# A change to a kernel

A Trainium2 kernel in raw Bass. Each change is traced through the code before it is run; then its result is given, and at the end why.

## The inputs

The reference program's inputs, by name, type and shape:

~~~text
x: float32 [12500, 64]
src: int32 [200000]
dst: int32 [200000]
edge_attr_64: float32 [200000, 64]
edge_type_8: int32 [200000]
edge_weight: float32 [200000]
node_type_4: int32 [12500]
L0_gnn_W1: float32 [64, 64]
L0_gnn_b1: float32 [64]
L0_gnn_W2: float32 [64, 64]
L0_gnn_b2: float32 [64]
L1_gnn_W1: float32 [64, 128]
L1_gnn_b1: float32 [128]
L1_gnn_W2: float32 [128, 64]
L1_gnn_b2: float32 [64]
L2_gnn_W0: float32 [64, 64]
L2_gnn_att0: float32 [1, 128]
L2_gnn_beta0: float32 [1]
L2_gnn_b0: float32 [64]
L2_gnn_W1: float32 [64, 64]
L2_gnn_att1: float32 [1, 128]
L2_gnn_beta1: float32 [1]
L2_gnn_b1: float32 [64]
L2_gnn_rW1: float32 [64, 64]
L2_gnn_rb1: float32 [64]
L2_gnn_rW2: float32 [64, 64]
L2_gnn_rb2: float32 [64]
L3_gnn_k_lin: float32 [4, 64, 64]
L3_gnn_q_lin: float32 [4, 64, 64]
L3_gnn_v_lin: float32 [4, 64, 64]
L3_gnn_a_lin: float32 [4, 64, 64]
L3_gnn_rel_att: float32 [8, 64, 64]
L3_gnn_rel_msg: float32 [8, 64, 64]
L3_gnn_rel_pri: float32 [8]
L3_gnn_skip: float32 [4]
~~~

## The kernel

This version passes the check below. Parts that the changes do not touch are left out, as marked.

~~~python
from contextlib import ExitStack
import concourse.bass as bass
from concourse import mybir
ALU = mybir.AluOpType
ACT = mybir.ActivationFunctionType
AX = mybir.AxisListType
F32 = mybir.dt.float32
BF16 = mybir.dt.bfloat16
I16 = mybir.dt.int16
I32 = mybir.dt.int32
U32 = mybir.dt.uint32
P = 128
C = 4
GE = P * C
N, E, F = 12500, 200000, 64
NT, NR = 4, 8
FULL = E // GE
STEPS = 8
GROUPS = -(-(FULL + 1) // STEPS) * STEPS
TAIL = E - GE
OVER = (FULL + 1) * GE - E
WIN = -(-N // P)
ND = -(-(N + P) // P) * P
OFF_IDLE = N
# ... lines 25 to 30 stand in the diff
CHUNKS = N // CH
BIG = 2.0 ** 99
LN_EPS = 1e-5
SM_EPS = 1e-16
COS_EPS2 = 1e-16
SLOPE = 0.2
def build(nc, io, out):
    with ExitStack() as ctx:
# ... lines 39 to 49 left out
            phase_sems.clear()
        def dram(name, shape, dt=F32):
            return nc.dram_tensor(name, shape, dt).ap()
        x1_d, x2_d, x3_d, h1_d, h2_d = (dram(f"{n}_d", (N, F)) for n in ("x1", "x2", "x3", "h1", "h2"))
        src_d = dram("src_d", (GROUPS + 1, P, C), I32)
        rel_d = dram("rel_d", (GROUPS + 1, P, C), I32)
# ... lines 56 to 62 stand in the diff
        stat_d = dram("stat_d", (ND, 3 * 4), BF16)
        stash_d = dram("stash_d", (GROUPS + 1, P, C * (F + 2)))
        reltab_d = dram("reltab_d", (NR * N, 2 * F))
        trash_d = dram("trash_d", (P, C * (F + 2)))
        acc = sb("acc", [P, ND])
        top = sb("top", [P, ND])
        iota16 = sb("iota16", [P, ND], I16)
        dstf = sb("dstf", [P, GROUPS * C + C])
        gate = sb("gate", [P, GROUPS * C + C])
        logit = sb("logit", [P, GROUPS * C + C])
        ecos = sb("ecos", [P, GROUPS * C + C])
        ident = sb("ident", [P, P])
        work = sb("work", [P, 5440])
        rows = [sb(f"rows{k}", [P, C, 2 * F]) for k in range(RING)]
        pay = [sb(f"pay{k}", [P, C, F + 1]) for k in range(RING)]
        dwin = [sb(f"dwin{k}", [P, 3 * (F + 2)], BF16) for k in range(RING)]
        idx = [sb(f"idx{k}", [P, C], I32) for k in range(RING)]
# ... lines 80 to 83 left out
        onehot = [work[:, k * 512:(k + 1) * 512].rearrange("p (c n) -> p c n", c=C) for k in range(RING)]
        turned = [work[:, 2048 + k * 256:2048 + (k + 1) * 256].bitcast(BF16) for k in range(RING)]
        block_ = [work[:, 3072 + k * 256:3072 + (k + 1) * 256].bitcast(BF16) for k in range(RING)]
# ... lines 87 to 103 left out
        def grouped(x):
            return x[0:FULL * GE].rearrange("(g p c) -> p g c", p=P, c=C)
        def tail(x):
            return x[TAIL:E].rearrange("(p c) -> p c", c=C)
        loaded, made, stored, sched = (sem(n) for n in ("loaded", "made", "prep_stored", "sched_stored"))
        acted, pooled, summed = sem("prep_acted"), sem("prep_pooled"), sem("steps_summed")
        cols = C * GROUPS
        raw_i = [top[:, k * 2048:k * 2048 + cols].bitcast(I32) for k in range(4)]
        raw_f = [acc[:, k * 2048:k * 2048 + cols] for k in range(6)]
        QP = GROUPS // 4
        spans = top[0:QP, 8192:8192 + 2048].bitcast(I32).rearrange("p (g e) -> p g e", g=4)
        spansf = acc[0:QP, 10240:10240 + 2048].rearrange("p (g e) -> p g e", g=4)
        lo, hi, nwin = small[0:QP, 0:4], small[0:QP, 4:8], small[0:QP, 8:12]
# ... lines 117 to 123 stand in the diff
        ones = small[:, 40:41]
        prod64 = work[0:64, 3072:3136]
        sg = wts[:, wcols["skip"][0]:wcols["beta"][1]]
        rel_made, windows_made, counts_made, total_made = (sem(n) for n in ("rel_made", "windows_made", "counts_made", "total_made"))
        with nc.Block() as block:
            loads = []
            @block.sync
            def _(sp):
                def load(dst, src):
                    loads.append(1)
                    sp.dma_start(dst, src).then_inc(loaded, 16)
                for k, name in enumerate(("dst", "src", "edge_weight", "edge_type_8")):
                    t = raw_i[k] if name != "edge_weight" else raw_f[5]
                    load(t[:, 0:C * FULL].rearrange("p (g c) -> p g c", c=C), grouped(io[name]))
                    for g in range(FULL, GROUPS):
                        load(t[:, C * g:C * g + C], tail(io[name]))
                full4 = FULL // 4
                load(spans[0:full4, :, :], io["dst"][0:full4 * 4 * GE].rearrange("(p g e) -> p g e", g=4, e=GE))
                for g in range(full4 * 4, GROUPS):
                    a = min(g * GE, TAIL)
                    load(spans[g // 4:g // 4 + 1, g % 4, :], io["dst"][a:a + GE].rearrange("(p e) -> p e", p=1))
                sp.wait_ge(pooled, 1)
                for name, key, k in (("W01", "L0_gnn_W1", 64), ("W02", "L0_gnn_W2", 64), ("W12", "L1_gnn_W2", 128),
                                     ("R1", "L2_gnn_rW1", 64), ("R2", "L2_gnn_rW2", 64)):
                    load(wt(name, k), io[key])
                load(wts[0:64, wcols["W11"][0]:wcols["W11"][1]], io["L1_gnn_W1"])
                load(wts[64:128, wcols["W11"][0]:wcols["W11"][1]], io["L1_gnn_W1"])
# ... lines 151 to 158 left out
                for t in range(NT):
                    a = wcols["skip"][0] + t // 2
                    load(wts[64 * (t % 2):64 * (t % 2) + 64, a:a + 1], io["L3_gnn_skip"][t:t + 1].partition_broadcast(64))
                for i, key in enumerate(("L2_gnn_beta0", "L2_gnn_beta1")):
                    a = wcols["beta"][0] + i
                    load(wts[:, a:a + 1], io[key].partition_broadcast(P))
                for name, key in (("b02", "L0_gnn_b2"), ("b12", "L1_gnn_b2"), ("bg0", "L2_gnn_b0"), ("bg1", "L2_gnn_b1"),
                                  ("rb2", "L2_gnn_rb2")):
                    load(bs(name), io[key].partition_broadcast(P))
                for name, key in (("att0", "L2_gnn_att0"), ("att1", "L2_gnn_att1")):
                    load(bs(name, 64), io[key].rearrange("a b -> (a b)").partition_broadcast(64))
                for name, key, k in (("b01", "L0_gnn_b1", 64), ("b11", "L1_gnn_b1", 128), ("rb1", "L2_gnn_rb1", 64)):
                    load(bs(name, k), io[key].rearrange("(a b) -> a b", b=1))
                sp.wait_ge(rel_made, 1)
                sp.dma_start(src_d[0:GROUPS].rearrange("g p c -> p g c"), raw_i[1].rearrange("p (g c) -> p g c", c=C)).then_inc(stored, 16)
                sp.dma_start(rel_d[0:GROUPS].rearrange("g p c -> p g c"), raw_i[2].rearrange("p (g c) -> p g c", c=C)).then_inc(stored, 16)
                sp.wait_ge(pooled, 2)
                sp.dma_start(iota_d.rearrange("(p a) b -> p (a b)", p=P), iota_i).then_inc(stored, 16)
                for d in (src_d, rel_d):
                    sp.dma_start(d[GROUPS], zero_i[:, 0:C]).then_inc(stored, 16)
                sp.dma_start(sched_d.rearrange("(p a) b -> p a b", p=P), idle).then_inc(stored, 16)
                sp.dma_start(dsttab_d[N:ND, :].rearrange("(p a) b -> p a b", p=(ND - N) // 2), dpad[0:(ND - N) // 2, :, :]).then_inc(stored, 16)
                sp.dma_start(stat_d[N:ND, :].rearrange("(p a) b -> p a b", p=(ND - N) // 2), dpad[0:(ND - N) // 2, :, 0:12]).then_inc(stored, 16)
                sp.wait_ge(windows_made, 1)
                sp.dma_start(base_d.rearrange("(p a) b -> p (a b)", p=QP), lo_i).then_inc(stored, 16)
                sp.dma_start(nwin_d.rearrange("(p a) b -> p (a b)", p=QP), hi_i).then_inc(stored, 16)
                sp.wait_ge(total_made, 1)
                sp.dma_start(iters_d, total_i).then_inc(stored, 16)
                sp.wait_ge(stored, 16 * 11)
# ... lines 188 to 195 stand in the diff
                nc.gpsimd.iota(iota16[:], pattern=[[1, ND]], base=0, channel_multiplier=0)
                nc.gpsimd.memset(ident[:], 0.0)
                nc.gpsimd.iota(iota_i, pattern=[[1, ND // P]], base=0, channel_multiplier=ND // P).then_inc(pooled, 1)
                pool.wait_ge(pooled, 2)
                nc.gpsimd.affine_select(out=ident[:], in_=ident[:], compare_op=ALU.not_equal, fill=1.0, base=0,
                                        pattern=[[-1, P]], channel_multiplier=1).then_inc(pooled, 1)
            @block.vector
            def _(dve):
                V = nc.vector
                add, mul = ALU.add, ALU.mult
# ... lines 206 to 210 left out
                def show(ins, signal):
                    ins.then_inc(signal, 1)
                    dve.wait_ge(signal, 1)
                dve.wait_ge(loaded, 16 * len(loads))
                dve.wait_ge(pooled, 3)
                link(V.tensor_copy(dstf[:, 0:cols], raw_i[0]))
                link(V.memset(dstf[0:OVER // C, C * FULL:C * FULL + C], -1.0))
                link(V.memset(dstf[:, C * (FULL + 1):], -1.0))
                link(V.tensor_copy(raw_f[1], raw_i[1]))
                link(V.tensor_copy(raw_f[2], raw_i[3]))
                link(V.scalar_tensor_tensor(raw_f[1], raw_f[2], float(N), raw_f[1], mul, add))
                show(V.tensor_copy(raw_i[2], raw_f[1]), rel_made)
                link(V.tensor_scalar(gate[:, 0:cols], raw_f[5], 4.0, -0.25, ALU.min, mul))
# ... lines 224 to 241 left out
                for i in range(2):
                    g, a = wcols[f"G{i}"][0], wcols[f"U{i}"][0]
                    att = bs(f"att{i}", 64)
                    for h in range(2):
                        link(V.tensor_tensor(prod64, wts[0:64, g:g + 64], att[:, 64 * h:64 * h + 64], mul))
                        link(V.tensor_reduce(wts[0:64, a + h:a + h + 1], prod64, AX.X, add))
# ... lines 248 to 250 left out
                link(V.tensor_tensor(ra, ra, wt("pri").unsqueeze(2).to_broadcast([64, NR, F]), mul))
                dve.wait_ge(acted, 1)
                link(V.tensor_scalar(sg, sg, 1.0, None, add))
                link(V.reciprocal(sg, sg))
                for i in range(2):
                    m, b = wcols["mix"][0] + 2 * i, wcols["beta"][0] + i
                    link(V.tensor_copy(wts[:, m + 1:m + 2], wts[:, b:b + 1]))
                    link(V.tensor_scalar(wts[:, m:m + 1], wts[:, b:b + 1], -1.0, 1.0, mul, add))
# ... lines 259 to 267 left out
                nc.scalar.activation(sg, sg, ACT.Exp, scale=-1.0).then_inc(acted, 1)
        with nc.Block() as block:
            @block.sync
            def _(sp):
                steps_n = sp.value_load(iters_d[0:1, 1:2], min_val=GROUPS, max_val=GROUPS * WIN)
# ... lines 273 to 281 stand in the diff
                    with sp.Fori(0, GROUPS) as g:
                        first = sp.value_load(base_d[bass.ds(g, 1), :], min_val=0, max_val=N - 1)
                        count = sp.value_load(nwin_d[bass.ds(g, 1), :], min_val=1, max_val=WIN)
                        with sp.Fori(0, count) as w:
# ... lines 286 to 296 stand in the diff
        def sweep(tag, kind, table=None, index_d=None):
            expand = kind in ("gat", "mix", "hgt")
            online = kind in ("gat", "hgt")
            R = {"sum": F, "sum_attr": 2 * F, "gat": 2, "mix": F + 1, "hgt": F + 1}[kind]
            width = {"sum": F, "sum_attr": F, "gat": F + 2, "mix": F + 2, "hgt": 2 * F}[kind]
            dw = 4 if kind == "mix" else F + 2
            L = dict(onehot=0, turned=0, turn_copied=0, blocked=0, expanded=0,
                     products=1, cos_summed=1, logit_summed=1, cos_scaled=1, leaky=1, cos_kept=1, masked=1, scored=1, spread=1,
                     max_found=2, max_hi=2, max_rest=2, max_mid=2, max_split=2, max_row=2, max_edge=2, fall=2, top_moved=2,
                     shifted=2, exped=2, relus=2, factors=2, paid=2, summed_=2, new_scaled=3, old_scaled=3, added=3)
            if kind in ("sum", "sum_attr"):
                L = dict(onehot=0, summed_=0, added=1)
            if kind == "mix":
                L = dict(onehot=0, turned=0, turn_copied=0, expanded=0, below=1, cos_part=1, gate_kept=1, shifted=1, exped=1,
                         gat_part=2, fused=2, weighed=2, gated=2, paid=3, summed_=3, added=4)
            S = {n: psem(f"{tag}_{n}") for n in L}
            s_idx = [psem(f"{tag}_idx{k}") for k in range(RING)]
            s_rows = [psem(f"{tag}_rows{k}") for k in range(RING)]
            s_dwin = [psem(f"{tag}_dwin{k}") for k in range(RING)] if expand else None
            s_attr = [psem(f"{tag}_attr{k}") for k in range(RING)] if kind == "sum_attr" else None
            s_stash = [psem(f"{tag}_stash{k}") for k in range(RING)] if kind == "gat" else None
            pool_cleared, dve_cleared = psem(f"{tag}_pool_cleared"), psem(f"{tag}_dve_cleared")
            last_rows = "scored" if kind == "gat" else "paid" if kind in ("mix", "hgt") else "summed_"
            by_target = stat_d if kind == "mix" else dsttab_d
            def rowv(k):
                if kind in ("sum", "sum_attr"):
                    return rows[k][:, :, 0:F]
                flat = rows[k][:].rearrange("p c f -> p (c f)")
                return flat[:, 0:C * width].rearrange("p (c f) -> p c f", c=C)
            turn_b, exp_b, sum_b = bank[0:2], bank[2:4], bank[6:8]
            spread_b, max_b = bank[4], bank[5]
            def w(eng, t, mine, name, ring=0):
                eng.wait_ge(S[name], t[0] + (t[1] - L[mine] + L[name] + 1 + PRIME - ring))
            def landed(eng, sem_, i, u, lag, per=16):
                eng.wait_ge(sem_, i * (per * (STEPS // RING)) + ((u - lag) // RING + 1) * per + 16)
            def prime(eng, *names):
# ... lines 333 to 365 stand in the diff
            @block.sync
            def _(sp):
                sp.wait_ge(pool_cleared, 1)
                sp.wait_ge(dve_cleared, 1)
                for k in range(RING):
                    if expand:
                        sp.dma_start(dwin[k][:, 0:3 * dw], by_target[0:P, :]).then_inc(s_dwin[k], 16)
                    if kind == "mix":
                        sp.dma_start(rowv(k), stash_d[k].rearrange("p (c f) -> p c f", c=C)).then_inc(s_rows[k], 16)
                    if kind == "gat":
                        sp.wait_ge(s_rows[k], 16)
                        sp.dma_start(stash_d[GROUPS].rearrange("p (c f) -> p c f", c=C), rowv(k)).then_inc(s_stash[k], 16)
                        sp.wait_ge(s_stash[k], 16)
                for k in range(RING):
                    if expand:
                        sp.wait_ge(s_dwin[k], 16)
                    if kind == "mix":
# ... lines 383 to 392 stand in the diff
                        sp.wait_ge(S[last_rows], i4 + (u + L[last_rows] + 1 + PRIME - RING))
                        sp.nop(nofuse=True)
                        if kind != "mix":
                            sp.dma_start(idx[k][:], index_d[bass.ds(grp[u], 1), :, :].rearrange("g p c -> (g p) c")).then_inc(s_idx[k], 16)
                        else:
                            sp.dma_start(rowv(k), stash_d[bass.ds(grp[u], 1), :, :].rearrange("g p (c f) -> (g p) c f", c=C)).then_inc(s_rows[k], 16)
                        if kind == "sum_attr":
                            sp.reg_alu(attr_reg, grp[u] * GE, TAIL, ALU.min)
                            e = sp.snap(attr_reg, min_val=0, max_val=TAIL)
                            sp.dma_start(rows[k][:, :, F:2 * F],
                                         io["edge_attr_64"][bass.ds(e, GE), :].rearrange("(p c) f -> p c f", c=C)).then_inc(s_attr[k], 16)
                        if expand:
                            w(sp, t, "expanded", "expanded", RING)
                            sp.nop(nofuse=True)
                            sp.dma_start(dwin[k][:, 0:3 * dw], by_target[bass.ds(off[u], P), :]).then_inc(s_dwin[k], 16)
                        if kind == "gat":
                            j = (u - 3) % RING
                            landed(sp, s_rows[j], i, u, 3, 64)
                            sp.nop(nofuse=True)
                            landed(sp, s_stash[k], i, u, 1)
# ... lines 413 to 419 stand in the diff
                        sp.nop(nofuse=True)
            @block.gpsimd
            def _(pool):
                if online:
                    nc.gpsimd.memset(top[0:R, :], -BIG)
                if expand:
# ... lines 426 to 435 left out
                for k in range(RING):
                    nc.gpsimd.dma_start(rowv(k), table[0:P * C, :].rearrange("(p c) f -> p c f", c=C)).then_inc(s_rows[k], 16)
                n = rounds(pool)
                with pool.Fori(0, n) as i:
                    i4 = pool.snap(i * STEPS)
                    for u in range(STEPS):
                        k = u % RING
                        pool.wait_ge(s_idx[k], i * (16 * (STEPS // RING)) + (u // RING + 1) * 16)
                        pool.wait_ge(S[last_rows], i4 + (u + L[last_rows] + 1 + PRIME - RING))
                        if kind == "gat":
                            landed(pool, s_stash[k], i, u, 1)
                        landed(pool, s_rows[k], i, u, RING, 64)
                        pool.nop(nofuse=True)
                        for c in range(C):
                            nc.gpsimd.indirect_dma_start(
                                out=rowv(k)[:, c, :], out_offset=None, in_=table,
                                in_offset=bass.IndirectOffsetOnAxis(ap=idx[k][:, c:c + 1].bitcast(U32), axis=0)).then_inc(s_rows[k], 16)
# ... lines 453 to 455 left out
            def _(pe):
# ... lines 457 to 460 left out
                with pe.Fori(0, n) as i:
                    i4 = pe.snap(i * STEPS)
                    for u in range(STEPS):
# ... lines 464 to 472 left out
                        if online:
# ... lines 474 to 478 left out
                            pe.transpose(max_b[0:R, 0:P], src, ident[:]).then_inc(S["max_row"], 1)
# ... lines 480 to 495 left out
                        def sum_rows():
# ... lines 497 to 501 left out
                            if kind == "sum_attr":
                                pe.wait_ge(s_attr[k], i * (16 * (STEPS // RING)) + (u // RING + 1) * 16)
# ... lines 504 to 525 left out
            def _(act):
# ... lines 527 to 533 left out
                with act.Fori(0, n) as i:
                    i4 = act.snap(i * STEPS)
                    for u in range(STEPS):
# ... lines 537 to 540 left out
                        if online:
# ... lines 542 to 546 left out
                            if kind == "gat":
                                nc.scalar.activation(pay[k][:, :, 0], shift[k], ACT.Exp)
                                nc.scalar.activation(pay[k][:, :, 1], cosine[k], ACT.Exp).then_inc(S["exped"], 1)
                            else:
                                nc.scalar.activation(pay[k][:, :, F], shift[k], ACT.Exp).then_inc(S["exped"], 1)
                            w(act, t, "relus", "fall")
                            nc.scalar.activation(relu2[k % 2][0:R, 0:P], drop[k % 2][0:R, :], ACT.Relu, scale=-1.0)
                            nc.scalar.activation(relu2[k % 2][0:R, P:2 * P], drop[k % 2][0:R, :], ACT.Relu).then_inc(S["relus"], 1)
                            w(act, t, "factors", "relus")
                            w(act, t, "factors", "added", RING)
                            nc.scalar.activation(factor[k][0:R, :], relu2[k % 2][0:R, :], ACT.Exp, scale=-1.0).then_inc(S["factors"], 1)
                        else:
                            k = (u - 1) % RING
                            w(act, t, "exped", "shifted")
                            nc.scalar.activation(shift[k], shift[k], ACT.Exp).then_inc(S["exped"], 1)
# ... lines 562 to 564 left out
                            nc.scalar.activation(pay[k][:, :, F], score[k], ACT.Exp).then_inc(S["gated"], 1)
            @block.vector
            def _(dve):
                prime(dve, *[x for x in L if x not in ("turned", "expanded", "spread", "max_row", "max_edge", "summed_",
# ... lines 569 to 572 left out
                V.memset(acc[0:R, :], 0.0)
                if kind == "gat":
                    V.memset(logit[:], 0.0)
                    V.memset(ecos[:], 0.0)
                V.memset(work[:], 0.0).then_inc(dve_cleared, 1)
                dve.wait_ge(pool_cleared, 1)
# ... lines 579 to 593 stand in the diff
                            w(dve, t, "max_found", "spread")
                            w(dve, t, "max_found", "blocked")
                            w(dve, t, "max_found", "max_row", RING)
                            dve.nop(nofuse=True)
                            signal(V.tensor_tensor_reduce(out=block_[k2], in0=spread_b[:, :], in1=block_[k2], scale=1.0, scalar=-BIG,
                                                          op0=ALU.add, op1=ALU.max, accum_out=gmax[k2][:, 0:1]), "max_found")
                        w(dve, t, "onehot", "summed_", RING)
# ... lines 601 to 606 stand in the diff
                            signal(V.tensor_copy(gpart[k2][:, 0:1], gmax[k2][:, 0:1]), "max_hi")
                            ex = exp_b[k1 % 2][:, 0:C * dw].rearrange("p (c f) -> p c f", c=C)
                            w(dve, t, "products", "expanded")
                            rows_in(dve, i, u, 1)
                            signal(V.tensor_tensor(prod[:], rowv(k1)[:, :, 0:F], ex[:, :, 0:F], ALU.mult), "products")
                            w(dve, t, "max_rest", "max_hi")
                            signal(V.tensor_tensor(grest[:], gmax[k2][:, 0:1], gpart[k2][:, 0:1], ALU.subtract), "max_rest")
                            w(dve, t, "scored", "products")
                            w(dve, t, "scored", "exped", RING)
                            if kind == "hgt":
                                signal(V.tensor_reduce(score[k1], prod[:], AX.X, ALU.add), "scored")
                            else:
                                signal(V.tensor_reduce(cosine[k1], prod[:], AX.X, ALU.add), "cos_summed")
                                signal(V.tensor_tensor(score[k1], rowv(k1)[:, :, F], ex[:, :, F], ALU.add), "logit_summed")
                            w(dve, t, "max_mid", "max_rest")
                            signal(V.tensor_copy(gpart[k2][:, 1:2], grest[:]), "max_mid")
                            if kind == "gat":
                                w(dve, t, "leaky", "logit_summed")
                                signal(V.scalar_tensor_tensor(score[k1], score[k1], SLOPE, score[k1], ALU.mult, ALU.max), "leaky")
                                signal(V.tensor_tensor(cosine[k1], cosine[k1], rowv(k1)[:, :, F + 1], ALU.mult), "cos_scaled")
                            w(dve, t, "max_split", "max_mid")
                            signal(V.tensor_tensor(gpart[k2][:, 2:3], grest[:], gpart[k2][:, 1:2], ALU.subtract), "max_split")
                            if kind == "gat":
                                w(dve, t, "masked", "leaky")
                                signal(V.tensor_tensor(score[k1], score[k1], ex[:, :, F + 1], ALU.mult), "masked")
                                w(dve, t, "cos_kept", "cos_scaled")
                                signal(V.tensor_tensor(ecos[:, bass.ds(col[u - 1], C)], ecos[:, bass.ds(col[u - 1], C)], cosine[k1], ALU.add), "cos_kept")
                                w(dve, t, "scored", "masked")
                                signal(V.tensor_tensor(logit[:, bass.ds(col[u - 1], C)], logit[:, bass.ds(col[u - 1], C)], score[k1], ALU.add), "scored")
                            w(dve, t, "shifted", "max_edge")
                            w(dve, t, "shifted", "exped", RING)
                            signal(V.tensor_tensor(shift[k2], score[k2], max_b[:, 128:128 + C], ALU.subtract), "shifted")
                            now = top[0:R, bass.ds(off[u - 2], P)]
                            w(dve, t, "fall", "relus", 2)
                            w(dve, t, "fall", "top_moved", 1)
                            signal(V.tensor_tensor(drop[k2 % 2][0:R, :], now, max_b[0:R, 0:P], ALU.subtract), "fall")
                            signal(V.tensor_tensor(now, now, max_b[0:R, 0:P], ALU.max), "top_moved")
                        if kind == "mix":
                            ex = exp_b[k1 % 2][:, 0:C * dw].rearrange("p (c f) -> p c f", c=C)
                            w(dve, t, "below", "expanded")
                            w(dve, t, "below", "gat_part", RING)
                            signal(V.tensor_tensor(shift[k1], logit[:, bass.ds(col[u - 1], C)], ex[:, :, 0], ALU.subtract), "below")
                            signal(V.tensor_tensor(ccol[k1], ecos[:, bass.ds(col[u - 1], C)], ex[:, :, 2], ALU.mult), "cos_part")
                            signal(V.tensor_copy(gcol[k1], gate[:, bass.ds(col[u - 1], C)]), "gate_kept")
                            w(dve, t, "shifted", "below")
                            signal(V.tensor_tensor(shift[k1], shift[k1], ex[:, :, 3], ALU.mult), "shifted")
                            rows_in(dve, i, u, 3)
                            w(dve, t, "paid", "gated")
                            w(dve, t, "paid", "summed_", RING)
                            signal(V.tensor_tensor(pay[k3][:, :, 0:F], rowv(k3)[:, :, 0:F], pay[k3][:, :, F:F + 1].to_broadcast([P, C, F]),
                                                   ALU.mult), "paid")
                            exk = exp_b[k2 % 2][:, 0:C * dw].rearrange("p (c f) -> p c f", c=C)
                            w(dve, t, "gat_part", "exped")
                            w(dve, t, "gat_part", "gated", RING)
                            signal(V.tensor_tensor(score[k2], shift[k2], exk[:, :, 1], ALU.mult), "gat_part")
                            w(dve, t, "fused", "gat_part")
                            w(dve, t, "fused", "cos_part")
                            signal(V.tensor_tensor(score[k2], score[k2], ccol[k2], ALU.add), "fused")
                            w(dve, t, "weighed", "fused")
                            w(dve, t, "weighed", "gate_kept")
                            signal(V.tensor_tensor(score[k2], score[k2], gcol[k2], ALU.mult), "weighed")
                        k = (u - L["added"]) % RING
                        total_ = acc[0:R, bass.ds(off[u - L["added"]], P)]
                        if online:
                            w(dve, t, "old_scaled", "factors")
                            w(dve, t, "old_scaled", "added", 1)
                            signal(V.tensor_tensor(scaled[0:R, P:2 * P], total_, factor[k][0:R, 0:P], ALU.mult), "old_scaled")
                            w(dve, t, "new_scaled", "summed_")
                            signal(V.tensor_tensor(scaled[0:R, 0:P], sum_b[k % 2][0:R, 0:P], factor[k][0:R, P:2 * P], ALU.mult), "new_scaled")
                            if kind == "hgt":
                                w(dve, t, "paid", "exped")
                                w(dve, t, "paid", "summed_", RING)
                                signal(V.tensor_tensor(pay[k2][:, :, 0:F], rowv(k2)[:, :, F:2 * F], pay[k2][:, :, F:F + 1].to_broadcast([P, C, F]),
                                                       ALU.mult), "paid")
                            w(dve, t, "added", "new_scaled")
                            w(dve, t, "added", "old_scaled")
                            signal(V.tensor_tensor(total_, scaled[0:R, 0:P], scaled[0:R, P:2 * P], ALU.add), "added")
                        else:
# ... lines 685 to 691 stand in the diff
        gpart = [sb(f"gpart{k}", [P, 4], BF16) for k in range(RING)]
        grest = sb("grest", [P, 1])
        score = [small[:, 64 + 4 * k:68 + 4 * k] for k in range(RING)]
        cosine = [small[:, 96 + 4 * k:100 + 4 * k] for k in range(RING)]
        shift = [small[:, 128 + 4 * k:132 + 4 * k] for k in range(RING)]
        gcol = [small[:, 160 + 4 * k:164 + 4 * k] for k in range(RING)]
        ccol = [small[:, 192 + 4 * k:196 + 4 * k] for k in range(RING)]
# ... lines 699 to 710 left out
        def chunk(x, it):
            return x[bass.ds(it * CH, CH), :].rearrange("(p j) f -> p j f", j=J)
        def by_j(x, rows_, it):
            return x[0:rows_, bass.ds(it * CH, CH)].rearrange("r (p j) -> r j p", j=J)
        def area(k, at_, size):
            return work[0:k, at_:at_ + size]
# ... lines 717 to 730 left out
        def linker(dve, signal, it, per):
            count = [0]
            def link(ins):
                count[0] += 1
                ins.then_inc(signal, 1)
                dve.wait_ge(signal, it * per + count[0])
# ... lines 737 to 739 left out
        def layernorm(dve, link, y, S, it, out_t=None, stored_=None):
# ... lines 741 to 746 left out
            V.tensor_scalar(m2, m2, 1.0 / F, LN_EPS, ALU.mult, ALU.add).then_inc(S["var_ready"], 1)
# ... lines 748 to 751 left out
            V.tensor_tensor(y if out_t is None else out_t, y, wide(m2), ALU.mult).then_inc(S["y_ready"], 1)
# ... lines 753 to 756 left out
        def node_mlp(tag, x_in, x_out, w1, b1, w2, b2, k1, m1_, source, extra=None):
# ... lines 758 to 761 left out
            with nc.Block() as block:
                @block.sync
                def _(sp):
# ... lines 765 to 767 left out
                    def load(c):
                        sp.dma_start(x_t, chunk(x_in, c)).then_inc(S["x_in"], 16)
                        if extra is not None:
                            sp.dma_start(more_t, chunk(extra, c)).then_inc(S["x_in"], 16)
# ... lines 772 to 795 left out
                def _(pe):
# ... lines 797 to 802 left out
                    def hidden(c):
                        pe.wait_ge(S["h_ready"], c + 1)
                        pe.nop(nofuse=True)
                        pe.matmul(bank[1][0:m1_, 0:CH], wt(w1, k1), t_a[0:k1, :], start=True, stop=True).then_inc(S["hidden"], 1)
# ... lines 807 to 836 left out
                def _(dve):
                    V = nc.vector
                    def make_h(c):
                        if source == "sums":
                            V.tensor_copy(jp(t_a[0:k1, :]), by_j(acc, k1, c)).then_inc(S["h_ready"], 1)
                            return
                        dve.wait_ge(S["x_turned"], c + 1)
                        if source == "x_and_sums":
                            V.tensor_tensor(jp(t_a[0:F, :]), jp(bank[0][0:F, 0:CH]), by_j(acc, F, c), ALU.add).then_inc(S["h_ready"], 1)
                        else:
                            V.tensor_copy(t_a[0:F, :], bank[0][0:F, 0:CH]).then_inc(S["h_ready"], 1)
                    def finish(c):
                        link = linker(dve, S["link"], c, per)
                        dve.wait_ge(S["mlp_out"], c + 1)
                        V.tensor_tensor(y_t, jf(bank[2][0:Q, 0:256]), bs(b2, Q).unsqueeze(1).to_broadcast([Q, J, F]), ALU.add).then_inc(S["mlp_used"], 1)
# ... lines 852 to 855 left out
                        V.tensor_tensor(y_t, y_t, x_t, ALU.add).then_inc(S["x_used"], 1)
# ... lines 857 to 866 left out
        def ahead(eng, it, by=1):
# ... lines 868 to 873 left out
        def in_parts(dve, link, parts, x, last):
# ... lines 875 to 878 left out
            V.tensor_tensor(parts[:, :, 2, :], x, parts[:, :, 1, :], ALU.subtract).then_inc(last, 1)
# ... lines 880 to 883 left out
        def node_gat_tables(tag, x_in, layer):
# ... lines 885 to 887 left out
            with nc.Block() as block:
                @block.sync
                def _(sp):
                    def load_for_norm(c):
                        sp.dma_start(xh_t, chunk(x_in, c)).then_inc(S["x_for_norm"], 16)
                    def load(c):
                        sp.dma_start(x_t, chunk(x_in, c)).then_inc(S["x_in"], 16)
# ... lines 895 to 939 left out
                def _(dve):
                    V = nc.vector
                    def squares(c):
                        dve.wait_ge(S["x_for_norm"], c * 16 + 16)
                        V.tensor_tensor(sq_t, xh_t, xh_t, ALU.mult).then_inc(S["norm_link"], 1)
                        dve.wait_ge(S["norm_link"], c * 2 + 1)
                        V.tensor_reduce(m4, sq_t, AX.X, ALU.add).then_inc(S["norm_link"], 1)
# ... lines 947 to 968 left out
                    V.memset(work[0:Q, 2600:2600 + 528], 1.0).then_inc(S["rows_ready"], 1)
# ... lines 970 to 976 left out
        def node_stats(tag, layer):
# ... lines 978 to 981 left out
            with nc.Block() as block:
# ... lines 983 to 992 left out
                def _(act):
                    nc.scalar.activation(ecos[:], ecos[:], ACT.Exp).then_inc(S["cos_exped"], 1)
# ... lines 995 to 1004 left out
                def _(dve):
# ... lines 1006 to 1008 left out
                    with dve.Fori(0, CHUNKS) as it:
                        link = linker(dve, S["link"], it, per)
                        link(V.tensor_copy(jp(t_a[0:1, :]), by_j(top, 1, it)))
                        V.tensor_copy(jp(t_b[0:2, :]), by_j(acc, 2, it)).then_inc(S["rows_copied"], 1)
# ... lines 1013 to 1023 left out
        def node_gat_out(tag, layer, h_out, twice):
# ... lines 1025 to 1027 left out
            with nc.Block() as block:
# ... lines 1029 to 1051 left out
                def _(dve):
                    V = nc.vector
                    with dve.Fori(0, CHUNKS) as it:
                        link = linker(dve, S["link"], it, per)
                        V.tensor_copy(jp(t_a[0:F + 1, :]), by_j(acc, F + 1, it)).then_inc(S["h_ready"], 1)
# ... lines 1057 to 1085 left out
        def turn_typed(pe, signal):
# ... lines 1087 to 1090 left out
            mm.then_inc(signal, 1)
        types = io["node_type_4"].rearrange("(n j) -> n j", j=J)
        rel_t = top[0:Q, 0:NR * J * 2 * F].rearrange("p (r j f) -> p r j f", r=NR, j=J)
        def node_relations(tag, x_in):
# ... lines 1095 to 1098 left out
            with nc.Block() as block:
                @block.sync
                def _(sp):
                    def load(at_it):
                        sp.dma_start(x_t, chunk(x_in, at_it)).then_inc(S["x_in"], 16)
                        sp.dma_start(typ_i, types[bass.ds(at_it * Q, Q), :]).then_inc(S["x_in"], 16)
# ... lines 1105 to 1182 left out
        def node_last(tag, x_in):
# ... lines 1184 to 1187 left out
            with nc.Block() as block:
                @block.sync
                def _(sp):
                    def load(at_it):
                        sp.dma_start(x_t, chunk(x_in, at_it)).then_inc(S["x_in"], 16)
                        sp.dma_start(typ_i, types[bass.ds(at_it * Q, Q), :]).then_inc(S["x_in"], 16)
# ... lines 1194 to 1229 left out
                def _(dve):
                    V = nc.vector
                    with dve.Fori(0, CHUNKS) as it:
                        link = linker(dve, S["link"], it, per)
                        V.tensor_copy(jp(t_c[0:F + 1, :]), by_j(acc, F + 1, it)).then_inc(S["h_ready"], 1)
# ... lines 1235 to 1247 left out
                        V.tensor_tensor(y_t, jf(bank[3][0:Q, 0:256]), x_t, ALU.add).then_inc(S["x_used"], 1)
# ... lines 1249 to 1301 left out
~~~

## The check

Each version is built for the chip and then run in the instruction-level simulator with its race detector on. The run must end, and the outputs must be finite and agree with the reference within bounds. A version can fail by a data race, a semaphore race, a deadlock, NaN or inf, wrong values, a read of memory that it has not written, or a refusal by the build. The simulator fills memory that was never written with NaN and refuses most reads of bytes that still belong to an earlier tile.

## Change 1, to the kernel above

~~~diff
--- before.py
+++ after.py
@@ -25,6 +25,7 @@
 RING = 4
 LAG = 4
 ROUNDS = -(-(GROUPS * WIN + LAG + STEPS) // (STEPS * P)) * P
+HALVES = 2 * ROUNDS + P
 PRIME = 8
 Q, J = 125, 4
 CH = Q * J
@@ -56,7 +57,7 @@
         iota_d = dram("iota_d", (ND, 1), I32)
         base_d = dram("base_d", (GROUPS, 1), I32)
         nwin_d = dram("nwin_d", (GROUPS, 1), I32)
-        sched_d = dram("sched_d", (ROUNDS, 2 * STEPS), I32)
+        sched_d = dram("sched_d", (HALVES, 2 * RING), I32)
         iters_d = dram("iters_d", (1, 2), I32)
         srctab_d = dram("srctab_d", (N, F + 2))
         dsttab_d = dram("dsttab_d", (ND, 3 * (F + 2)), BF16)
@@ -117,7 +118,7 @@
         lo_i, hi_i = small[0:QP, 16:20].bitcast(I32), small[0:QP, 20:24].bitcast(I32)
         nsum = small[0:QP, 24:25]
         total, total_i = small[0:1, 32:34], small[0:1, 36:38].bitcast(I32)
-        idle = work[:, 0:ROUNDS // P * 2 * STEPS].bitcast(I32).rearrange("p (a b) -> p a b", b=2 * STEPS)
+        idle = work[:, 0:HALVES // P * 2 * RING].bitcast(I32).rearrange("p (a b) -> p a b", b=2 * RING)
         iota_i = work[:, 1024:1024 + ND // P].bitcast(I32)
         dpad = work[:, 1200:1200 + 3 * (F + 2)].bitcast(BF16).rearrange("p (a b) -> p a b", a=2)
         zero_i = work[:, 2048:2048 + C].bitcast(I32)
@@ -188,8 +189,8 @@
             @block.gpsimd
             def _(pool):
                 nc.gpsimd.memset(wts[:], 0.0).then_inc(pooled, 1)
-                nc.gpsimd.memset(idle[:, :, 0:STEPS], OFF_IDLE)
-                nc.gpsimd.memset(idle[:, :, STEPS:], GROUPS)
+                nc.gpsimd.memset(idle[:, :, 0:RING], OFF_IDLE)
+                nc.gpsimd.memset(idle[:, :, RING:], GROUPS)
                 nc.gpsimd.memset(zero_i, 0)
                 nc.gpsimd.memset(dpad, 0.0)
                 nc.gpsimd.memset(ones, 1.0)
@@ -273,9 +274,9 @@
                 at_reg, off_reg, place_reg = (sp.alloc_register(n) for n in ("step_at", "step_off", "step_place"))
                 cells = sched_d.rearrange("r (q b) -> (r q) b", b=1)
                 with sp.If(steps_n == GROUPS):
-                    sp.dma_start(sched_d[0:GROUPS // STEPS, 0:STEPS], base_d.rearrange("(r q) b -> r (q b)", q=STEPS)).then_inc(sched, 16)
-                    sp.dma_start(sched_d[0:GROUPS // STEPS, STEPS:2 * STEPS],
-                                 iota_d[0:GROUPS, :].rearrange("(r q) b -> r (q b)", q=STEPS)).then_inc(sched, 16)
+                    sp.dma_start(sched_d[0:GROUPS // RING, 0:RING], base_d.rearrange("(r q) b -> r (q b)", q=RING)).then_inc(sched, 16)
+                    sp.dma_start(sched_d[0:GROUPS // RING, RING:2 * RING],
+                                 iota_d[0:GROUPS, :].rearrange("(r q) b -> r (q b)", q=RING)).then_inc(sched, 16)
                     sp.wait_ge(sched, 32)
                 with sp.Else():
                     sp.reg_mov(at_reg, 0)
@@ -286,11 +287,11 @@
                             s = sp.snap(at_reg, min_val=0, max_val=GROUPS * WIN - 1)
                             sp.reg_mov(off_reg, first + w * P)
                             o = sp.snap(off_reg, min_val=0, max_val=N - 1)
-                            place = s * 2 - s % STEPS
+                            place = s * 2 - s % RING
                             sp.reg_mov(place_reg, place)
-                            place = sp.snap(place_reg, min_val=0, max_val=2 * STEPS * ROUNDS - STEPS - 1)
+                            place = sp.snap(place_reg, min_val=0, max_val=2 * RING * HALVES - RING - 1)
                             sp.dma_start(cells[bass.ds(place, 1), :], iota_d[bass.ds(o, 1), :]).then_inc(sched, 16)
-                            sp.dma_start(cells[bass.ds(place + STEPS, 1), :], iota_d[bass.ds(g, 1), :]).then_inc(sched, 16)
+                            sp.dma_start(cells[bass.ds(place + RING, 1), :], iota_d[bass.ds(g, 1), :]).then_inc(sched, 16)
                             sp.reg_add(at_reg, at_reg, 1)
                             sp.wait_ge(sched, (s + 1) * 32)
                             sp.nop(nofuse=True)
@@ -333,33 +334,22 @@
                 for n in names:
                     if n in S:
                         eng.sem_inc(S[n], PRIME)
-            def load_round(eng, i, lag_off, lag_grp):
-                regs, old_off, old_grp = carried[eng.engine.name]
-                eng.load(regs, sched_d[bass.ds(i, 1), :])
-                off = {u: eng.snap(regs[u], min_val=0, max_val=N) for u in range(STEPS)}
-                grp = {u: eng.snap(regs[STEPS + u], min_val=0, max_val=GROUPS) for u in range(STEPS)}
-                for b in range(1, lag_off + 1):
-                    off[-b] = eng.snap(old_off[b], min_val=0, max_val=N)
-                for b in range(1, lag_grp + 1):
-                    grp[-b] = eng.snap(old_grp[b], min_val=0, max_val=GROUPS)
-                return off, grp
-            def carry_round(eng, lag_off, lag_grp):
-                regs, old_off, old_grp = carried[eng.engine.name]
-                for b in range(1, lag_off + 1):
-                    eng.reg_mov(old_off[b], regs[STEPS - b])
-                for b in range(1, lag_grp + 1):
-                    eng.reg_mov(old_grp[b], regs[2 * STEPS - b])
-            def idle_before(eng, lag_off, lag_grp):
+            def start_schedule(eng):
                 if eng.engine.name not in carried:
-                    regs = [eng.alloc_register(f"round_{q}") for q in range(2 * STEPS)]
-                    old_off = [eng.alloc_register(f"old_off_{q}") for q in range(RING + 1)]
-                    old_grp = [eng.alloc_register(f"old_grp_{q}") for q in range(RING + 1)]
-                    carried[eng.engine.name] = regs, old_off, old_grp
-                _, old_off, old_grp = carried[eng.engine.name]
-                for b in range(1, lag_off + 1):
-                    eng.reg_mov(old_off[b], OFF_IDLE)
-                for b in range(1, lag_grp + 1):
-                    eng.reg_mov(old_grp[b], GROUPS)
+                    carried[eng.engine.name] = [[eng.alloc_register(f"{what}_{q}") for q in range(STEPS)] for what in ("window", "group")]
+                offs, grps = carried[eng.engine.name]
+                for q in range(RING, STEPS):
+                    eng.reg_mov(offs[q], OFF_IDLE)
+                    eng.reg_mov(grps[q], GROUPS)
+                load_half(eng, 0, 0)
+                return ({u: eng.snap(offs[u % STEPS], min_val=0, max_val=N) for u in range(-LAG, STEPS)},
+                        {u: eng.snap(grps[u % STEPS], min_val=0, max_val=GROUPS) for u in range(-LAG, STEPS)})
+            def load_half(eng, row, half):
+                offs, grps = carried[eng.engine.name]
+                eng.load(offs[half * RING:half * RING + RING] + grps[half * RING:half * RING + RING], sched_d[bass.ds(row, 1), :])
+            def load_behind(eng, i, u):
+                if u % RING == RING - 1:
+                    load_half(eng, i * 2 + (1 if u < RING else 2), 1 if u < RING else 0)
             block = ctx2.enter_context(nc.Block())
             def rounds(eng):
                 return eng.value_load(iters_d[0:1, 0:1], min_val=1, max_val=ROUNDS)
@@ -383,10 +373,8 @@
                         sp.wait_ge(s_rows[k], 16)
                 n = rounds(sp)
                 attr_reg = sp.alloc_register(f"{tag}_attr_at") if kind == "sum_attr" else None
-                lag_g = 3 if kind == "gat" else 0
-                idle_before(sp, 0, lag_g)
+                off, grp = start_schedule(sp)
                 with sp.Fori(0, n) as i:
-                    off, grp = load_round(sp, i, 0, lag_g)
                     i4 = sp.snap(i * STEPS)
                     for u in range(STEPS):
                         t, k = (i4, u), u % RING
@@ -413,7 +401,7 @@
                             sp.nop(nofuse=True)
                             sp.dma_start(stash_d[bass.ds(grp[u - 3], 1), :, :].rearrange("g p (c f) -> (g p) c f", c=C),
                                          rowv(j)).then_inc(s_stash[j], 16)
-                    carry_round(sp, 0, lag_g)
+                        load_behind(sp, i, u)
                 if kind == "gat":
                     for k in range(RING):
                         sp.wait_ge(s_stash[k], n * (16 * (STEPS // RING)) + 16)
@@ -579,15 +567,13 @@
                 dve.wait_ge(dve_cleared, 1)
                 n = rounds(dve)
                 back = L["added"]
-                gback = 1 if expand else 0
-                idle_before(dve, back, gback)
+                off, grp = start_schedule(dve)
                 with dve.Fori(0, n) as i:
-                    off, grp = load_round(dve, i, back, gback)
                     i4 = dve.snap(i * STEPS)
-                    col = {u: dve.snap(grp[u] * C) for u in grp}
                     for u in range(STEPS):
                         t, k = (i4, u), u % RING
                         k1, k2, k3 = (u - 1) % RING, (u - 2) % RING, (u - 3) % RING
+                        col = {u: grp[u] * C, u - 1: grp[u - 1] * C}
                         def signal(ins, name):
                             ins.then_inc(S[name], 1)
                         if online:
@@ -601,6 +587,8 @@
                         signal(V.tensor_tensor(onehot[k], iota16[:, bass.ds(off[u], P)].unsqueeze(1).to_broadcast([P, C, P]),
                                                dstf[:, bass.ds(col[u], C)].unsqueeze(2).to_broadcast([P, C, P]),
                                                ALU.is_equal), "onehot")
+                        if back < RING:
+                            load_behind(dve, i, u)
                         if online:
                             w(dve, t, "max_hi", "max_found")
                             w(dve, t, "max_hi", "max_edge", RING)
@@ -685,7 +673,8 @@
                             w(dve, t, "added", "summed_")
                             w(dve, t, "added", "added", 1)
                             signal(V.tensor_tensor(total_, total_, sum_b[k % 2][0:R, 0:P], ALU.add), "added")
-                    carry_round(dve, back, gback)
+                        if back >= RING:
+                            load_behind(dve, i, u)
         carried = {}
         warm = small[:, 240:241]
         gmax = [sb(f"gmax{k}", [P, 2]) for k in range(RING)]
~~~

### Trace

1. The diff, hunk by hunk.
   - New constant `HALVES = 2 * ROUNDS + P`.
   - `sched_d` changes from `(ROUNDS, 16)` to `(HALVES, 8)`.
   - `idle` in `work` takes the new shape, and its two memsets split at `RING`.
   - The fast branch copies `base_d` and `iota_d` in rows of four. The slow branch places cells at `s * 2 - s % RING`.
   - `load_round`, `carry_round` and `idle_before` give way to `start_schedule`, `load_half` and `load_behind`. They use 16 registers per engine, and the snaps are taken once per sweep.
   - In the sync stream, `start_schedule(sp)` stands before `Fori`, and `load_behind` ends each step.
   - In the vector stream the same applies. `col` becomes an expression formed in each step, and `load_behind` stands after `onehot` or after `added`.

2. Sizes. FULL = 390 and GROUPS = 392. ROUNDS = ceil((38416 + 12) / 1024) * 128 = 4864, and HALVES = 9728 + 128 = 9856. `idle` takes 9856 / 128 * 8 = 616 columns of `work` against 608 before. `iota_i` starts at 1024, so nothing overlaps. The store `"(p a) b -> p a b"` with a = 77 and b = 8 matches `idle`. Both halves of each row are filled by the memsets, and the GpSimd increment and `sp.wait_ge(pooled, 2)` remain where they were. The store still adds one increment of 16, so `16 * 11` stands.

3. The fast branch. `sched_d[0:98, 0:4]` receives 392 values of `base_d` as 98 rows of 4, and columns 4 to 7 receive the group numbers. Shapes agree, and `sp.wait_ge(sched, 32)` covers both copies.

4. The slow branch. Step s belongs in row s // 4, column s % 4, at cell 8 * (s // 4) + s % 4 = 2s - s % 4. For s = 5 that is 9, which is row 1, column 1. For s = 38415 it is 76827, and the group cell is 76831. The bound is 78843 for the first cell, and the tensor has 78848 cells. This closes.

5. Rows read in the sweep. `load_behind` at u = 3 reads row 2i + 1 into registers 4 to 7. At u = 7 it reads row 2i + 2 into registers 0 to 3. The last possible trip, i = 4863, reads row 9728, inside 9856 and filled by `idle`. No access leaves the tensor.

6. Does the reload overwrite a physical register still needed? For the online kinds `back` = 3. At u = 2, `off[-1]` is register 7, used before the load at u = 3. After the load at u = 3 the older uses are `off[0]`, `off[1]` and `grp[2]`, in the lower half. For `mix`, `back` = 4: at u = 3 `added` uses `off[-1]`, register 7, and the load comes afterwards under `if back >= RING`. For `gat` on sync, u = 3 uses `grp[0]`. The placement suits a scheme in which the values follow the registers.

7. Do they follow them? `start_schedule` first sets registers 4 to 7 to idle, then loads row 0 into 0 to 3, and then executes `eng.snap(offs[u % STEPS], ...)` for u from -4 to 7, all before `Fori`. The removed `load_round` took its snaps inside the loop, after each `eng.load`. The loop now contains `load_half`, which rewrites registers, but no snap of `offs` or `grps`.

8. What a snap holds can be tested against the schedule builder. It has `s = sp.snap(at_reg, ...)`, then `sp.reg_add(at_reg, at_reg, 1)`, then `sp.wait_ge(sched, (s + 1) * 32)`. For s = 0, two copies of 16 have been issued. If `s` is the value at the snap, the wait is for 32 and is met. If `s` followed `at_reg`, the wait would be for 64 and would never be met. The code therefore reads a snap as a value fixed when it is taken. Whether this branch runs depends on the input, so this is strong evidence and not a proof. The names agree with it, as does the old care to snap again after each load.

9. Consequence under that reading, with the fast branch's 392 steps.
   - At the start, `off[0..3]` hold the bases of groups 0 to 3. `off[4..7]` and `off[-4..-1]` hold 12500. `grp[4..7]` and the negative entries hold 392.
   - Trip i = 0: steps 0 to 3 are right, but steps 4 to 7 treat groups 4 to 7 as idle.
   - Trip i = 1 should handle groups 8 to 15. It uses groups 0 to 3 again and then four idle steps.
   - Trip i = 48 does the same.

10. Does this end in a hang first? All waits in `w` and `landed` use `t`, `i`, `u` and constants, never `off` or `grp`, so counts still match. Every engine's loop still runs `n` trips. No deadlock follows.

11. Does it end in a race or an unwritten read? On sync, the `gat` stash goes to `stash_d[grp[u - 3]]`, and repeated destinations now occur. Step u waits `landed(sp, s_stash[k], i, u, 1)`. Slot k = u % 4 is the one whose stash was issued at step u - 1, since (u - 1 - 3) % 4 = u % 4. Each stash write therefore lands before the next is issued, as the Trainium skill's page "DMA: Bandwidth & Descriptors" requires: the full completion count, not queue order. The mix sweep reads groups 0 to 3 and 392, all of them written. Row 392 is also written by the stash priming.

12. Values in the first sweep. `total_` is `acc[0:R, off]`, where only the windows of groups 0 to 3 and the idle window receive sums. Groups 4 to 391 never contribute to their nodes. The index loads also use frozen `grp` values, so the same few gathered rows return on each trip. The sums for nearly all targets stay at the cleared 0.0, which is finite. The repeated ones grow by a factor near 49, also finite. `ecos` may reach about 49 times a cosine, and its exponential stays within fp32.

13. Remaining places. `col` holds `grp[u] * C`, at most 1568. `dstf` has 392 * 4 + 4 = 1572 columns, so a slice of 4 fits. `eng.load` now receives two separate groups of four registers. No printed line tells whether that is allowed. If snaps instead followed the registers, steps 5 and 6 show the schedule would be sound. One doubt would remain: whether a cached product for register 7, formed at u = 0, is reused at u = 7.

14. Forecast. Sizes, cells, semaphore counts and reload placement close. The likely fault is that window and group values are snapped once before `Fori` while `load_half` changes only the registers underneath. Every sweep would then repeat groups 0 to 3 and skip the rest, on every schedule, with finite but wrong outputs. The uncertainty is the exact meaning of `snap`, which step 8 settles only by indirect evidence.

Verdict before the run: it gives wrong values (chance of passing: 30 in 100).

### Result

The version produced NaN or inf.

~~~text
NonfiniteError: dt.float32@small_set+128:[[256, 128], [1, 4]]_acted has 500 nonfinite elements, 97.65625%
~~~

## Trying a fix

Steps 7 to 9 found it: frozen snaps. The message names `small_set` columns 128 to 131, `shift[0]`; 500 of 512 values are nonfinite. Likely the `mix` Exp overflowed: `logit` of group 0 was added once per trip, while `top` kept one maximum.

~~~diff
--- before.py
+++ after.py
@@ -343,12 +343,18 @@
                     eng.reg_mov(grps[q], GROUPS)
                 load_half(eng, 0, 0)
-                return ({u: eng.snap(offs[u % STEPS], min_val=0, max_val=N) for u in range(-LAG, STEPS)},
-                        {u: eng.snap(grps[u % STEPS], min_val=0, max_val=GROUPS) for u in range(-LAG, STEPS)})
+            def snapped(eng, steps):
+                offs, grps = carried[eng.engine.name]
+                return ({u: eng.snap(offs[u % STEPS], min_val=0, max_val=N) for u in steps},
+                        {u: eng.snap(grps[u % STEPS], min_val=0, max_val=GROUPS) for u in steps})
             def load_half(eng, row, half):
                 offs, grps = carried[eng.engine.name]
                 eng.load(offs[half * RING:half * RING + RING] + grps[half * RING:half * RING + RING], sched_d[bass.ds(row, 1), :])
-            def load_behind(eng, i, u):
+            def load_behind(eng, i, u, off, grp):
                 if u % RING == RING - 1:
                     load_half(eng, i * 2 + (1 if u < RING else 2), 1 if u < RING else 0)
+                    if u < RING:
+                        new_off, new_grp = snapped(eng, range(RING, STEPS))
+                        off.update(new_off)
+                        grp.update(new_grp)
             block = ctx2.enter_context(nc.Block())
             def rounds(eng):
@@ -374,6 +380,7 @@
                 n = rounds(sp)
                 attr_reg = sp.alloc_register(f"{tag}_attr_at") if kind == "sum_attr" else None
-                off, grp = start_schedule(sp)
+                start_schedule(sp)
                 with sp.Fori(0, n) as i:
+                    off, grp = snapped(sp, range(-LAG, RING))
                     i4 = sp.snap(i * STEPS)
                     for u in range(STEPS):
@@ -402,5 +409,5 @@
                             sp.dma_start(stash_d[bass.ds(grp[u - 3], 1), :, :].rearrange("g p (c f) -> (g p) c f", c=C),
                                          rowv(j)).then_inc(s_stash[j], 16)
-                        load_behind(sp, i, u)
+                        load_behind(sp, i, u, off, grp)
                 if kind == "gat":
                     for k in range(RING):
@@ -568,6 +575,7 @@
                 n = rounds(dve)
                 back = L["added"]
-                off, grp = start_schedule(dve)
+                start_schedule(dve)
                 with dve.Fori(0, n) as i:
+                    off, grp = snapped(dve, range(-LAG, RING))
                     i4 = dve.snap(i * STEPS)
                     for u in range(STEPS):
@@ -589,5 +597,5 @@
                                                ALU.is_equal), "onehot")
                         if back < RING:
-                            load_behind(dve, i, u)
+                            load_behind(dve, i, u, off, grp)
                         if online:
                             w(dve, t, "max_hi", "max_found")
@@ -675,5 +683,5 @@
                             signal(V.tensor_tensor(total_, total_, sum_b[k % 2][0:R, 0:P], ALU.add), "added")
                         if back >= RING:
-                            load_behind(dve, i, u)
+                            load_behind(dve, i, u, off, grp)
         carried = {}
         warm = small[:, 240:241]
~~~

Each trip now snaps steps -4 to 3 from the registers left by the previous trip, and steps 4 to 7 after row 2i + 1 arrives. Row 2i + 2 is snapped at the next trip's start, so the half-row loads take effect. Waits and counts stay the same. The remaining risks are the number of live registers, the load into two separate register groups, and a cached product; the first looks lower than in the passing version. Chance of passing: 82 in 100.

The patched version passed the check.

The run confirms that fresh snaps in each trip, and for steps 4 to 7 after `load_half`, cure the fault; the patched version was not run on a chip. It does not confirm the overflow route, a guess that rests partly on left-out lines. "Each trip" is too wide: trip 0 takes its first snaps from what `start_schedule` set. The half-row loads stay; the snaps taken once per sweep are given up.

## Why change 1 failed

The rule that decides the case comes from the code: `s = sp.snap(at_reg, ...)` is still used as the old value after `sp.reg_add(at_reg, at_reg, 1)`, so a snap keeps what the register held when it was taken. Before the change, `load_round` snapped inside `Fori` after each `eng.load`. By the code, a chip would execute the same stale operands.

The trace in hindsight. Step 14 went wrong with "finite but wrong outputs": it rested on step 12, which checked only `acc` and `ecos`. Step 12 bounded `ecos` at "about 49 times a cosine" but never applied the same factor to `logit`, which the `scored` line accumulates in the same way. Following `logit` through `below` and `shifted` into `ACT.Exp` would have shown an exponent that can grow with the number of trips wherever the repeated score is positive. fp32 `Exp` overflows above about 88.7. The tables from which the scores and `ex[:, :, 3]` come are filled in left-out lines, so the count of nonfinite elements cannot be derived.

Step 13's doubt about a cached product does not explain this result. The patched version still forms `grp[u] * C` in each step, from snaps taken in the same trip. Step 6's reload placement stands, and the patched version keeps it.

To carry over. When snaps move out of a loop whose registers are reloaded inside it, check whether each use still gets a fresh value. If it does not, follow every repeated accumulator into any exponential before calling the outcome finite.
